# A change to a kernel

A Trainium2 kernel in raw Bass. Each change is traced through the code before it is run; then its result is given, and at the end why.

## The inputs

The reference program's inputs, by name, type and shape:

~~~text
L0_attn_resid: float32 [2, 1024, 128]
L0_attn_norm_w: float32 [128]
L0_attn_skip_w: float32 [256, 128]
L0_attn_in_w: float32 [256, 128]
L0_attn_conv_w: float32 [256, 1, 4]
L0_attn_conv_b: float32 [256]
L0_attn_Wd1: float32 [64, 256]
L0_attn_Wd2_w: float32 [256, 64]
L0_attn_Wd2_b: float32 [256]
L0_attn_WB: float32 [16, 256]
L0_attn_WC: float32 [16, 256]
L0_attn_A_log: float32 [256, 16]
L0_attn_W_D: float32 [256]
L0_attn_out_w: float32 [128, 256]
L0_ffn_Wqkv: float32 [6, 128, 3072]
L0_ffn_q_scale: float32 [6, 64]
L0_ffn_k_scale: float32 [6, 64]
L0_ffn_Wo: float32 [6, 1024, 128]
L0_ffn_ln_g: float32 [6, 128]
L0_ffn_ln_b: float32 [6, 128]
L0_ffn_W1: float32 [6, 128, 682]
L0_ffn_b1: float32 [6, 682]
L0_ffn_W2: float32 [6, 341, 128]
L0_ffn_b2: float32 [6, 128]
L0_c: float32 [2, 128]
L0_wmod: float32 [128, 768]
~~~

## The kernel

This version passes the check below. Parts that the changes do not touch are left out, as marked.

~~~python
from contextlib import ExitStack
import numpy as np
import concourse.bass as bass
from concourse import mybir
F32 = mybir.dt.float32
BF16 = mybir.dt.bfloat16
ALU = mybir.AluOpType
ACT = mybir.ActivationFunctionType
AX = mybir.AxisListType
P = 128
B, L, D = 2, 1024, 128
T = B * L
TILES = T // P
CH = 512
NCH = T // CH
E, N, DDELTA, DCONV = 256, 16, 64, 4
HALVES = E // P
EPS = 1e-5
DEPTH, HEADS, DH, WIN = 6, 16, 64, 32
INNER = HEADS * DH
PAIRS = HEADS // 2
STEP = 256
STEPS = T // STEP
PER_LAYER = PAIRS * STEPS
DI = int(D * 4 * 2 / 3)
MT = [(0, 128), (128, 128), (256, DI - 256)]
PAD = WIN
NEG = -1e30
LN_SCALE = 2.0 ** 16
NVEC = 9
def wait(eng, sem, value):
    if isinstance(value, int) and value <= 0:
        return
    eng.wait_ge(sem, value)
def load_exp_ln(nc, act):
    act.add_instruction(mybir.InstLoadActFuncSet(name=nc.get_next_instruction_name(), act_func_set_id=6))
def stand(eng, sem):
    eng.sem_inc(sem, 1)
def bcast_last(ap, n):
    return ap.unsqueeze(len(ap.shape)).to_broadcast(list(ap.shape) + [n])
def mamba_block(nc, d, keep):
    with ExitStack() as ctx:
        def sb(name, shape, dt=F32):
            return ctx.enter_context(nc.sbuf_tensor(name, shape, dt))
        def sem(name):
            return ctx.enter_context(nc.semaphore(name))
        XT, XRES, XS, MOD, ident, ones, epsc = (keep[k] for k in ("XT", "XRES", "XS", "MOD", "ident", "ones", "epsc"))
        ps = keep["ps"]
        x_in = sb("x_in", [P, TILES, D])
        H1 = sb("H1", [P, T])
        XN = sb("XN", [P, T])
        scr = sb("scr", [P, 10, L])
        XP = sb("XP", [P, HALVES, B, L + DCONV - 1])
        XC = sb("XC", [P, HALVES, T])
        DL = sb("DL", [P, HALVES, T])
        U = sb("U", [P, HALVES, T])
        SK = sb("SK", [P, HALVES, T])
        T1 = sb("T1", [DDELTA, T])
        mid_t = sb("mid_t", [2 * N, T], BF16)
        BCS = sb("BCS", [6 * N, T], BF16)
        SEL = sb("SEL", [6 * N, 2 * N, P], BF16)
        w_in = sb("w_in", [P, E])
        w_skip = sb("w_skip", [P, E])
        w_cat = sb("w_cat", [P, HALVES, DDELTA + 2 * N])
        w_d2 = sb("w_d2", [DDELTA, E])
        w_out = sb("w_out", [P, HALVES, D])
        w_mod = sb("w_mod", [P, 6 * D])
        cT = sb("cT", [P, B])
        cols = sb("cols", [P, HALVES, 3 + DCONV])
        norm_w = sb("norm_w", [P, 1])
        a_log = sb("a_log", [P, HALVES, N])
        a_neg = sb("a_neg", [P, HALVES, N])
        gtmp = sb("gtmp", [P, 2, 2, B])
        flat = scr[:].rearrange("p a b -> p (a b)")
        def role(k, c):
            return flat[:, (k * NCH + c) * CH:(k * NCH + c + 1) * CH]
        BCF = U[0:2 * N, 0, :]
        R1 = U[0:2 * N, 1, :]
        AE = [scr[:, 0, :], scr[:, 1, :]]
        BB = [scr[:, 2, :], scr[:, 3, :]]
        DU = [scr[:, 4, :], scr[:, 5, :]]
        HS = [scr[:, 6, :], scr[:, 7, :]]
        HC = [scr[:, 8, :], scr[:, 9, :]]
        ld_x, ld_w = sem("ld_x"), sem("ld_w")
        s_sel, s_const, s_id0, s_id, s_pads = sem("s_sel"), sem("s_const"), sem("s_id0"), sem("s_id"), sem("s_pads")
        s_silu_c, s_mod, s_mod_sb, s_modf = sem("s_silu_c"), sem("s_mod"), sem("s_mod_sb"), sem("s_modf")
        s_xtp, s_xt = sem("s_xtp"), sem("s_xt")
        mean_ps, cen, sq, var_ps, std, rstd, z, hh = (sem("n_" + k) for k in
                                                      ("mean_ps", "cen", "sq", "var_ps", "std", "rstd", "z", "h"))
        r_sq, r_ps, r_std, r_rstd, xn = (sem("r_" + k) for k in ("sq", "ps", "std", "rstd", "xn"))
        pj_ps, pj = sem("pj_ps"), sem("pj")
        conv, xc = sem("conv"), sem("xc")
        cat_ps, t1c, bcf, hi, r1, midc, lo = (sem(k) for k in ("cat_ps", "t1c", "bcf", "hi", "r1", "midc", "lo"))
        dl_ps, sp_abs, sp_exp, sp_ln, relu_d, delta, u_done = (
            sem(k) for k in ("dl_ps", "sp_abs", "sp_exp", "sp_ln", "relu_d", "delta", "u_done"))
        s_aexp, s_aneg = sem("s_aexp"), sem("s_aneg")
        b_ps, b_sb, c_ps, ae, du, scan, hc, yacc = (
            sem(k) for k in ("b_ps", "b_sb", "c_ps", "ae", "du", "scan", "hc", "yacc"))
        y_d, y_g, o_ps, o_h, x_new = (sem(k) for k in ("y_d", "y_g", "o_ps", "o_h", "x_new"))
        m2_ps, cen2, sq2, v2_ps, std2, rstd2, z2, h2 = (sem("m2_" + k) for k in
                                                        ("mean_ps", "cen", "sq", "var_ps", "std", "rstd", "z", "h"))
        kept, xs_ready = sem("kept"), sem("xs_ready")
        loads = [
            (w_mod[:], d["wmod"]), (cT[:], d["cT"]),
            (w_in[:], d["in_wT"]), (w_skip[:], d["skip_wT"]), (norm_w[:], d["norm_w"]),
            (cols[:], d["cols"]), (w_cat[:], d["w_cat"]), (w_d2[:], d["Wd2T"]), (a_log[:], d["A_log"]),
            (w_out[:], d["out_wT"]),
        ]
        all_w = 16 * len(loads)
        def chunk(t, c):
            return t[:, c * CH:(c + 1) * CH]
        def modcol(j, b):
            return MOD[:, j, b:b + 1]
        block = ctx.enter_context(nc.Block())
        @block.sync
        def _(sp):
            sp.dma_start(x_in[:], d["x"]).then_inc(ld_x, 16)
            for dst, src in loads:
                sp.dma_start(dst, src).then_inc(ld_w, 16)
            sp.wait_ge(ld_x, 16)
            sp.wait_ge(ld_w, all_w)
        @block.tensor
        def _(pe):
            def layer_norm(src_ready, mean_sem, cen_sem, sq_sem, var_sem, std_sem):
                for i in range(NCH + 1):
                    if i < NCH:
                        wait(pe, src_ready, i + 1)
                        wait(pe, cen_sem, i - 1)
                        nc.tensor.matmul(ps[:, 2 + i % 2, :], ones[:], chunk(XT, i),
                                         start=True, stop=True).then_inc(mean_sem, 1)
                    if i >= 1:
                        c = i - 1
                        wait(pe, sq_sem, c + 1)
                        wait(pe, std_sem, c - 1)
                        nc.tensor.matmul(ps[:, 4 + c % 2, :], ones[:], role(1, c),
                                         start=True, stop=True).then_inc(var_sem, 1)
            pe.wait_ge(s_id, 1)
            pe.wait_ge(ld_x, 16)
            for c in range(NCH):
                wait(pe, s_xt, c - 1)
                for k in range(CH // P):
                    mm = nc.tensor.transpose(ps[:, c % 2, k * P:(k + 1) * P], x_in[:, c * 4 + k, :], ident[:])
# ... lines 143 to 145 left out
            for j in range(6):
                mm = nc.tensor.matmul(ps[:, 7, j * B:(j + 1) * B], w_mod[:, j * D:(j + 1) * D], cT[:],
                                      start=True, stop=True)
            mm.then_inc(s_mod, 1)
            pe.wait_ge(s_const, 1)
            layer_norm(s_xt, mean_ps, cen, sq, var_ps, std)
            pe.wait_ge(s_mod_sb, 1)
            for c in range(NCH):
                wait(pe, r_sq, c + 1)
                wait(pe, r_std, c - 1)
                nc.tensor.matmul(ps[:, 6 + c % 2, :], ones[:], role(1, c), start=True, stop=True).then_inc(r_ps, 1)
            for c in range(NCH):
                pe.wait_ge(xn, c + 1)
                for k in range(4):
                    q = 4 * c + k
                    if c < 2:
                        pe.wait_ge(xn, NCH)
                    wait(pe, pj, q - 7)
                    w = (w_in, w_skip)[k // 2]
                    nc.tensor.matmul(ps[:, q % 8, :], w[:, (k % 2) * P:(k % 2 + 1) * P], chunk(XN, c),
                                     start=True, stop=True).then_inc(pj_ps, 1)
            pe.wait_ge(pj, 4 * NCH)
            pe.wait_ge(xc, HALVES * B)
            for c in range(NCH):
                for h in range(HALVES):
                    mm = nc.tensor.matmul(ps[0:DDELTA + 2 * N, c, :], w_cat[:, h, :], chunk(XC[:, h, :], c),
                                          start=(h == 0), stop=(h == HALVES - 1))
                mm.then_inc(cat_ps, 1)
            for n in range(NCH * HALVES):
                c, h = n // 2, n % 2
                wait(pe, t1c, c + 1)
                wait(pe, relu_d, n - 3)
                wait(pe, sp_abs, n - 3)
                nc.tensor.matmul(ps[:, 4 + n % 4, :], w_d2[:, h * P:(h + 1) * P], chunk(T1, c),
                                 start=True, stop=True).then_inc(dl_ps, 1)
            def spread(row, bank, b):
                for k in range(2):
                    mm = nc.tensor.matmul(ps[:, bank + k, :], SEL[:, row, :],
                                          BCS[:, b * L + k * CH:b * L + (k + 1) * CH], start=True, stop=True)
                return mm
            def spread_b(b, n):
                wait(pe, b_sb, b * N + n)
                spread(n, 0, b).then_inc(b_ps, 1)
            def state(b, n, first=False, ahead=True, last=False):
                if ahead:
                    spread_b(b, n + 2)
                wait(pe, hc, (b * N + n) * HALVES)
                spread(n + N, 2, b).then_inc(c_ps, 1)
                for h in range(HALVES):
                    pe.wait_ge(hc, (b * N + n) * HALVES + h + 1)
                    if first:
                        wait(pe, y_d, b * HALVES)
                    for k in range(2):
                        mm = nc.tensor.matmul(ps[:, 4 + 2 * h + k, :], ident[:], HC[h][:, k * CH:(k + 1) * CH],
                                              start=first, stop=last, skip_group_check=True)
                    mm.then_inc(yacc, 1)
            pe.wait_ge(lo, 1)
            pe.wait_ge(s_sel, 4)
            pe.wait_ge(sp_abs, NCH * HALVES)
            pe.wait_ge(relu_d, NCH * HALVES)
            for b in range(B):
                spread_b(b, 0)
                spread_b(b, 1)
                state(b, 0, first=True)
                with pe.Fori(1, N - 2) as n:
                    state(b, n)
                state(b, N - 2, ahead=False)
                state(b, N - 1, ahead=False, last=True)
            for c in range(NCH):
                pe.wait_ge(y_g, 2 * (c // 2) + 2)
                if c == 0:
                    pe.wait_ge(y_g, 2 * B)
                for h in range(HALVES):
                    mm = nc.tensor.matmul(ps[:, c, :], w_out[:, h, :], chunk(XC[:, h, :], c),
                                          start=(h == 0), stop=(h == HALVES - 1))
                mm.then_inc(o_ps, 1)
            pe.wait_ge(x_new, NCH)
            layer_norm(x_new, m2_ps, cen2, sq2, v2_ps, std2)
        @block.scalar
        def _(act):
            def layer_norm(cen_sem, sq_sem, var_sem, std_sem):
                for i in range(NCH + 1):
                    if i < NCH:
                        act.wait_ge(cen_sem, i + 1)
                        nc.scalar.activation(role(1, i), role(0, i), ACT.Square).then_inc(sq_sem, 1)
                    if i >= 1:
                        c = i - 1
                        act.wait_ge(var_sem, c + 1)
                        nc.scalar.activation(role(2, c), ps[:, 4 + c % 2, :], ACT.Sqrt,
                                             bias=epsc[:]).then_inc(std_sem, 1)
            act.wait_ge(ld_w, all_w)
            nc.scalar.activation(cT[:], cT[:], ACT.Silu).then_inc(s_silu_c, 1)
            for c in range(NCH):
                act.wait_ge(s_xtp, c + 1)
                nc.scalar.copy(chunk(XT, c), ps[:, c % 2, :]).then_inc(s_xt, 1)
            act.wait_ge(s_const, 1)
            layer_norm(cen, sq, var_ps, std)
# ... lines 243 to 254 left out
            for q in range(4 * NCH):
                c, k = q // 4, q % 4
                act.wait_ge(pj_ps, q + 1)
                if k < 2:
                    dst = XP[:, k, c // 2, DCONV - 1 + (c % 2) * CH:DCONV - 1 + (c % 2 + 1) * CH]
                    nc.scalar.copy(dst, ps[:, q % 8, :]).then_inc(pj, 1)
                else:
                    nc.scalar.activation(chunk(SK[:, k - 2, :], c), ps[:, q % 8, :], ACT.Silu).then_inc(pj, 1)
            for n in range(HALVES * B):
# ... lines 264 to 266 left out
                nc.scalar.activation(v, v, ACT.Silu).then_inc(xc, 1)
            nc.scalar.activation(a_neg[:], a_log[:], ACT.Exp).then_inc(s_aexp, 1)
            for c in range(NCH):
                act.wait_ge(cat_ps, c + 1)
                nc.scalar.copy(chunk(T1, c), ps[0:DDELTA, c, :]).then_inc(t1c, 1)
                nc.scalar.copy(chunk(BCF, c), ps[DDELTA:DDELTA + 2 * N, c, :]).then_inc(bcf, 1)
            NS = NCH * HALVES
            for n in range(NS):
                c, h = n // 2, n % 2
                act.wait_ge(dl_ps, n + 1)
                nc.scalar.activation(role(0, n), ps[:, 4 + n % 4, :], ACT.Abs, bias=cols[:, h, 1:2]).then_inc(sp_abs, 1)
            for n in range(NS):
                act.wait_ge(sp_abs, n + 1)
                nc.scalar.activation(role(0, n), role(0, n), ACT.Exp, scale=-1.0).then_inc(sp_exp, 1)
            for n in range(NS):
                act.wait_ge(sp_exp, n + 1)
                nc.scalar.activation(role(0, n), role(0, n), ACT.Ln, bias=1.0).then_inc(sp_ln, 1)
            def copy_b(b, n, par):
                act.wait_ge(b_ps, b * N + n + 1)
                wait(act, du, (b * N + n - 1) * HALVES)
                nc.scalar.copy(BB[par], ps[:, 0:2, :].rearrange("p a b -> p (a b)")).then_inc(b_sb, 1)
            def decay(b, n, h):
                t = (b * N + n) * HALVES + h
                wait(act, scan, t - 1)
                nc.scalar.activation(AE[h], DL[:, h, b * L:(b + 1) * L], ACT.Exp,
                                     scale=a_neg[:, h, bass.ds(n, 1)]).then_inc(ae, 1)
            act.wait_ge(delta, NS)
            act.wait_ge(u_done, HALVES)
            act.wait_ge(s_aneg, 1)
            for b in range(B):
                def two(m, b=b, last=False):
                    for dn in range(2):
                        if not (last and dn == 1):
                            copy_b(b, 2 * m + dn + 1, 1 - dn)
                        for h in range(HALVES):
                            decay(b, 2 * m + dn, h)
                copy_b(b, 0, 0)
                two(0)
                with act.Fori(1, N // 2 - 1) as m:
                    two(m)
                two(N // 2 - 1, last=True)
            layer_norm(cen2, sq2, v2_ps, std2)
            for c in range(NCH):
                act.wait_ge(h2, c + 1)
                nc.scalar.copy(XS[0:D // 2, c // 2, PAD + (c % 2) * CH:PAD + (c % 2 + 1) * CH],
                               XT[0:D // 2, c * CH:(c + 1) * CH]).then_inc(xs_ready, 1)
        @block.vector
        def _(dve):
            def layer_norm(mean_sem, cen_sem, std_sem, rstd_sem, z_sem):
                for i in range(NCH + 2):
                    if i < NCH:
                        dve.wait_ge(mean_sem, i + 1)
                        nc.vector.tensor_tensor(role(0, i), chunk(XT, i), ps[:, 2 + i % 2, :],
                                                ALU.subtract).then_inc(cen_sem, 1)
                    if i >= 1 and i - 1 < NCH:
                        c = i - 1
                        dve.wait_ge(std_sem, c + 1)
                        nc.vector.reciprocal(role(2, c), role(2, c)).then_inc(rstd_sem, 1)
                        dve.wait_ge(rstd_sem, c + 1)
                        dve.wait_ge(cen_sem, c + 1)
                        nc.vector.tensor_tensor(role(3, c), role(0, c), role(2, c), ALU.mult).then_inc(z_sem, 1)
            dve.wait_ge(s_mod, 1)
            nc.vector.tensor_copy(MOD[:].rearrange("p j b -> p (j b)"), ps[:, 7, 0:6 * B]).then_inc(s_mod_sb, 1)
            dve.wait_ge(s_mod_sb, 1)
            for i, j in enumerate((1, 4)):
                nc.vector.tensor_scalar(MOD[:, j, :], MOD[:, j, :], 1.0, None, ALU.add).then_inc(s_modf, 1)
            for i, j in enumerate((2, 5)):
                nc.vector.tensor_scalar(gtmp[:, i, 0, :], MOD[:, j, :], 0.0, 2.0, ALU.is_ge, ALU.mult).then_inc(s_modf, 1)
                nc.vector.scalar_tensor_tensor(gtmp[:, i, 1, :], MOD[:, j, :], -1.0, MOD[:, j, :],
                                               ALU.mult, ALU.max).then_inc(s_modf, 1)
            dve.wait_ge(s_modf, 6)
            nc.vector.tensor_scalar(gtmp[:, :, 1, :], gtmp[:, :, 1, :], 0.25, None, ALU.max).then_inc(s_modf, 1)
            dve.wait_ge(s_modf, 7)
            for i, j in enumerate((2, 5)):
                nc.vector.scalar_tensor_tensor(MOD[:, j, :], gtmp[:, i, 0, :], -1.0, gtmp[:, i, 1, :],
                                               ALU.add, ALU.mult).then_inc(s_modf, 1)
            layer_norm(mean_ps, cen, std, rstd, z)
            for c in range(NCH):
# ... lines 345 to 348 left out
                nc.vector.scalar_tensor_tensor(chunk(XN, c), chunk(H1, c), norm_w[:, 0:1], role(2, c),
                                               ALU.mult, ALU.mult).then_inc(xn, 1)
            G = HALVES * B
            for k in range(DCONV):
                for n in range(G):
                    h, b = n % 2, n // 2
                    o = XC[:, h, b * L:(b + 1) * L]
                    tap = DCONV - 1 - k
                    src = XP[:, h, b, tap:tap + L]
                    w = cols[:, h, 3 + tap:4 + tap]
                    if k == 0:
                        dve.wait_ge(pj, 4 * (2 * b + 2))
                        dve.wait_ge(s_pads, 2)
                        nc.vector.tensor_scalar(o, src, w, cols[:, h, 0:1], ALU.mult, ALU.add).then_inc(conv, 1)
                    else:
                        dve.wait_ge(conv, G * (k - 1) + n + 1)
                        nc.vector.scalar_tensor_tensor(o, src, w, o, ALU.mult, ALU.add).then_inc(conv, 1)
            dve.wait_ge(s_aexp, 1)
            nc.vector.tensor_scalar(a_neg[:], a_neg[:], -1.0, None, ALU.mult).then_inc(s_aneg, 1)
            dve.wait_ge(bcf, NCH)
            nc.vector.tensor_copy(BCS[0:2 * N, :], BCF).then_inc(hi, 1)
            dve.wait_ge(hi, 1)
            nc.vector.tensor_tensor(R1, BCF, BCS[0:2 * N, :], ALU.subtract).then_inc(r1, 1)
            dve.wait_ge(r1, 1)
            nc.vector.tensor_copy(mid_t[:], R1).then_inc(midc, 1)
            dve.wait_ge(midc, 1)
            nc.vector.tensor_copy(BCS[2 * N:4 * N, :], mid_t[:])
            nc.vector.tensor_tensor(BCS[4 * N:6 * N, :], R1, mid_t[:], ALU.subtract).then_inc(lo, 1)
            for n in range(NCH * HALVES):
                c, h = n // 2, n % 2
                dve.wait_ge(sp_abs, n + 1)
                nc.vector.tensor_scalar(chunk(DL[:, h, :], c), ps[:, 4 + n % 4, :], cols[:, h, 1:2], 0.0,
                                        ALU.add, ALU.max).then_inc(relu_d, 1)
            for n in range(NCH * HALVES):
                c, h = n // 2, n % 2
                dve.wait_ge(relu_d, n + 1)
                dve.wait_ge(sp_ln, n + 1)
                v = chunk(DL[:, h, :], c)
                nc.vector.tensor_tensor(v, v, role(0, n), ALU.add).then_inc(delta, 1)
            dve.wait_ge(delta, NCH * HALVES)
            dve.wait_ge(lo, 1)
            for h in range(HALVES):
                nc.vector.tensor_tensor(U[:, h, :], DL[:, h, :], XC[:, h, :], ALU.mult).then_inc(u_done, 1)
            def do_scan(b, n, h):
                t = (b * N + n) * HALVES + h
                dve.wait_ge(ae, t + 1)
                dve.wait_ge(du, t + 1)
                wait(dve, hc, t - 1)
                nc.vector.tensor_tensor_scan(HS[h], AE[h], DU[h], 0.0, ALU.mult, ALU.add).then_inc(scan, 1)
            def do_hc(b, n, h):
                t = (b * N + n) * HALVES + h
                dve.wait_ge(scan, t + 1)
                dve.wait_ge(c_ps, b * N + n + 1)
                wait(dve, yacc, t - 1)
                nc.vector.tensor_tensor(HC[h], HS[h], ps[:, 2:4, :].rearrange("p a b -> p (a b)"),
                                        ALU.mult).then_inc(hc, 1)
            for b in range(B):
                def one(n, b=b):
                    do_scan(b, n, 1)
                    do_hc(b, n, 0)
                    do_scan(b, n + 1, 0)
                    do_hc(b, n, 1)
                do_scan(b, 0, 0)
                one(0)
                with dve.Fori(1, N - 1) as n:
                    one(n)
                do_scan(b, N - 1, 1)
                do_hc(b, N - 1, 0)
                do_hc(b, N - 1, 1)
                for h in range(HALVES):
                    dve.wait_ge(yacc, (b + 1) * N * HALVES - 1 + h)
                    v = XC[:, h, b * L:(b + 1) * L]
                    nc.vector.scalar_tensor_tensor(v, v, cols[:, h, 2:3],
                                                   ps[:, 4 + 2 * h:6 + 2 * h, :].rearrange("p a b -> p (a b)"),
                                                   ALU.mult, ALU.add).then_inc(y_d, 1)
            for c in range(NCH):
                dve.wait_ge(o_ps, c + 1)
                nc.vector.tensor_tensor(chunk(H1, c), chunk(H1, c), ps[:, c, :], ALU.add).then_inc(o_h, 1)
                dve.wait_ge(o_h, c + 1)
                nc.vector.scalar_tensor_tensor(chunk(XT, c), chunk(H1, c), modcol(2, c // 2), chunk(XT, c),
                                               ALU.mult, ALU.add).then_inc(x_new, 1)
            dve.wait_ge(x_new, NCH)
            layer_norm(m2_ps, cen2, std2, rstd2, z2)
            dve.wait_ge(s_pads, 2)
            for c in range(NCH):
                dve.wait_ge(h2, c + 1)
                n = CH - c % 2
                nc.vector.tensor_copy(XS[D // 2:D, c // 2, PAD + 1 + (c % 2) * CH:PAD + 1 + (c % 2) * CH + n],
                                      XT[D // 2:D, c * CH:c * CH + n]).then_inc(xs_ready, 1)
        @block.gpsimd
        def _(pool):
            nc.gpsimd.memset(ident[:], 0.0).then_inc(s_id0, 1)
            pool.wait_ge(s_id0, 1)
            nc.gpsimd.affine_select(out=ident[:], in_=ident[:], compare_op=ALU.not_equal, fill=1.0, base=0,
                                    pattern=[[-1, P]], channel_multiplier=1).then_inc(s_id, 1)
            nc.gpsimd.memset(ones[:], 1.0 / D)
            nc.gpsimd.memset(epsc[:], EPS).then_inc(s_const, 1)
            nc.gpsimd.memset(XP[:, :, :, 0:DCONV - 1], 0.0).then_inc(s_pads, 1)
            nc.gpsimd.memset(XS[:, :, 0:PAD + 1], 0.0).then_inc(s_pads, 1)
            nc.gpsimd.memset(SEL[:], 0.0).then_inc(s_sel, 1)
            for k in range(3):
                pool.wait_ge(s_sel, k + 1)
                nc.gpsimd.affine_select(out=SEL[:], in_=SEL[:], compare_op=ALU.not_equal, fill=1.0, base=-2 * N * k,
                                        pattern=[[-1, 2 * N], [0, P]], channel_multiplier=1).then_inc(s_sel, 1)
            def modulate(z_sem, out, j_scale, j_shift, out_sem):
                for c in range(NCH):
                    pool.wait_ge(z_sem, c + 1)
                    nc.gpsimd.tensor_scalar(chunk(out, c), role(3, c), modcol(j_scale, c // 2), modcol(j_shift, c // 2),
                                            ALU.mult, ALU.add).then_inc(out_sem, 1)
            pool.wait_ge(s_modf, 9)
            modulate(z, H1, 1, 0, hh)
            def drive(b, n, par, h):
                t = (b * N + n) * HALVES + h
                pool.wait_ge(b_sb, b * N + n + 1)
                wait(pool, scan, t - 1)
                nc.gpsimd.tensor_tensor(DU[h], U[:, h, b * L:(b + 1) * L], BB[par], ALU.mult).then_inc(du, 1)
            def gate(b, h):
                pool.wait_ge(y_d, b * HALVES + h + 1)
                v = XC[:, h, b * L:(b + 1) * L]
                nc.gpsimd.tensor_tensor(v, v, SK[:, h, b * L:(b + 1) * L], ALU.mult).then_inc(y_g, 1)
            for b in range(B):
                def two(m, b=b):
                    for dn in range(2):
                        for h in range(HALVES):
                            drive(b, 2 * m + dn, dn, h)
                if b > 0:
                    for h in range(HALVES):
                        gate(b - 1, h)
                pool.wait_ge(u_done, HALVES)
                two(0)
                with pool.Fori(1, N // 2) as m:
                    two(m)
            for h in range(HALVES):
                gate(B - 1, h)
            for c in range(NCH):
                pool.wait_ge(x_new, c + 1)
                nc.gpsimd.tensor_copy(chunk(XRES, c), chunk(XT, c)).then_inc(kept, 1)
            pool.wait_ge(kept, NCH)
            pool.wait_ge(cen2, NCH)
            modulate(z2, XT, 4, 3, h2)
def transformer_block(nc, d, keep):
    with ExitStack() as ctx:
        def sb(name, shape, dt=F32):
            return ctx.enter_context(nc.sbuf_tensor(name, shape, dt))
        def sem(name):
            return ctx.enter_context(nc.semaphore(name))
        XT, XRES, XS, MOD, ident, ones, epsc = (keep[k] for k in ("XT", "XRES", "XS", "MOD", "ident", "ones", "epsc"))
        ps = keep["ps"]
        W = sb("W", [P, PAIRS, 3, P])
        WO = sb("WO", [P, PAIRS, D])
        W1 = sb("W1", [P, 2 * DI])
        W2 = sb("W2", [P, 3, D])
        VEC = sb("VEC", [P, NVEC, DEPTH])
        CUR = sb("CUR", [P, NVEC])
        QKS = sb("QKS", [P, DEPTH, 2, DH])
        QK4 = sb("QK4", [P, 2, 2, DH])
        TC = sb("TC", [P, L // P, 2 * P])
        TS = sb("TS", [P, L // P, 2 * P])
        MASK = sb("MASK", [P, 2, 2, P])
        lnb = sb("lnb", [P, 1])
        QKT = sb("QKT", [P, 2, B, PAD + L])
        V = sb("V", [P, TILES, 4, DH + 1])
        OT = sb("OT", [P, NCH, PAIRS, CH])
        RAW = sb("RAW", [P, 2, 8, DH])
        SQ = sb("SQ", [P, 2, 8, DH])
        PC = sb("PC", [P, 2, 8, DH])
        PS = sb("PS", [P, 2, 8, DH])
        QK = sb("QK", [P, 2, 8, DH])
        SS = sb("SS", [P, 2, 8])
        RN = sb("RN", [P, 2, 8])
        SM = sb("SM", [P, 2, 4, DH])
        MX = sb("MX", [P, 2, 4])
        PR = sb("PR", [P, 2, 2, P])
        PT = sb("PT", [P, 2, 2, P])
        RC = sb("RC", [P, 2, 4])
        ON = sb("ON", [P, 2, 4, DH])
        OUT = sb("OUT", [P, TILES, D])
# ... lines 526 to 538 left out
        NCONST = 5 + 3
        qkv_dram = d["Wqkv"].rearrange("l p (t i m) -> l p i t m", t=3, i=PAIRS)
        wo_dram = d["Wo"].rearrange("l (i p) m -> l p i m", p=P)
        def tokens(c):
            return slice(c * CH, (c + 1) * CH)
        def xs_cols(c):
            return XS[:, c // 2, PAD + (c % 2) * CH:PAD + (c % 2 + 1) * CH]
        def scratch(c, k):
            return OT[:, c, k, :]
        block = ctx.enter_context(nc.Block())
        @block.sync
        def _(sp):
            sp.wait_ge(s_vz, 1)
            sp.dma_start(VEC[:, 0:3, :], d["vec3"]).then_inc(ld_c, 16)
            for part in range(2):
                for m, (lo_, size) in enumerate(MT):
                    sp.dma_start(VEC[0:size, 3 + 3 * part + m, :],
                                 d["b1T"][part * DI + lo_:part * DI + lo_ + size, :]).then_inc(ld_c, 16)
            sp.dma_start(QKS[:], d["qks"]).then_inc(ld_c, 16)
            sp.dma_start(MASK[:].rearrange("p a b c -> p (a b c)"), d["mask"]).then_inc(ld_c, 16)
            def load_pair(l, i):
                sp.dma_start(W[:, i, :, :], qkv_dram[l, :, i]).then_inc(w_qkv, 16)
            def load_tables():
                sp.dma_start(TC[:], d["tcos"]).then_inc(w_tab, 16)
                sp.dma_start(TS[:], d["tsin"]).then_inc(w_tab, 16)
            def load_w1(l):
                sp.dma_start(W1[:], d["W1"][l]).then_inc(w_1, 16)
            def load_w2(l):
                sp.dma_start(W2[:, 0:2, :], d["W2"][l, 0:256, :].rearrange("(k p) m -> p k m", p=P)).then_inc(w_2, 16)
                sp.dma_start(W2[0:DI - 256, 2, :], d["W2"][l, 256:DI, :]).then_inc(w_2, 16)
            load_tables()
            for i in range(PAIRS):
                load_pair(0, i)
            sp.dma_start(WO[:], wo_dram[0]).then_inc(w_o, 16)
            load_w1(0)
            load_w2(0)
            with sp.Fori(1, DEPTH) as l:
                with sp.Fori(0, PAIRS) as i:
                    sp.wait_ge(qkv_ps, (l - 1) * PER_LAYER + i * STEPS + STEPS)
                    load_pair(l, i)
                sp.wait_ge(prods, l * PER_LAYER)
                load_tables()
                sp.wait_ge(wo_ps, l * NCH)
                sp.dma_start(WO[:], wo_dram[l]).then_inc(w_o, 16)
                sp.wait_ge(w1_ps, l * NCH * 3)
                load_w1(l)
                sp.wait_ge(w2_ps, l * NCH)
                load_w2(l)
            for c in range(NCH):
                sp.wait_ge(fcp, c + 1)
                sp.dma_start(d["out"][:, 4 * c:4 * c + 4, :], OUT[:, 4 * c:4 * c + 4, :]).then_inc(stored, 16)
            sp.wait_ge(stored, 16 * NCH)
            sp.wait_ge(w_qkv, 16 * PAIRS * DEPTH)
            sp.wait_ge(w_tab, 32 * DEPTH)
            sp.wait_ge(w_o, 16 * DEPTH)
            sp.wait_ge(w_1, 16 * DEPTH)
            sp.wait_ge(w_2, 32 * DEPTH)
        class Step:
            def __init__(self, eng, l, i, s, lag, head, tail):
                self.eng, self.head = eng, head
                self.before = s - lag
                self.on = not (head and s < lag) and not (tail and s >= lag)
                self.s = (s - lag) % STEPS
                self.pair = i + (s - lag) // STEPS
                self.n = l * PER_LAYER + i * STEPS + (s - lag)
                self.par = (s - lag) % 2
            def made(self, sem):
                self.eng.wait_ge(sem, self.n + 1)
            def freed(self, sem, ago):
                if not (self.head and self.before < ago):
                    self.eng.wait_ge(sem, self.n - ago + 1)
        def layer_steps(eng, l, run, between=()):
            for s in range(STEPS):
                run(0, s, True, False)
            with eng.Fori(1, PAIRS) as i:
                for s in range(STEPS):
                    run(i, s, False, False)
            for s in range(5):
                run(PAIRS, s, False, True)
                if s < len(between):
                    between[s]()
        def slot_quad(j):
            return (j % 4) // 2, (j // 4) * 2 + j % 2
        @block.tensor
        def _(pe):
            with pe.Fori(0, DEPTH) as l:
                def run(i, s, head, tail):
                    def at(lag):
                        return Step(pe, l, i, s, lag, head, tail)
# ... lines 628 to 723 left out
                def mean(c):
                    pe.wait_ge(xs_top, NCH * l + c + 1)
                    pe.wait_ge(xs_bot, NCH * l + c + 1)
                    if c >= 1:
                        pe.wait_ge(cen, NCH * l + c)
                    nc.tensor.matmul(ps[:, 2, :], ones[:], xs_cols(c), start=True, stop=True).then_inc(mean_ps, 1)
                def var(c):
                    pe.wait_ge(fsq, NCH * l + c + 1)
                    if c >= 1:
                        pe.wait_ge(std, NCH * l + c)
                    nc.tensor.matmul(ps[:, 3, :], ones[:], scratch(c, 1), start=True, stop=True).then_inc(var_ps, 1)
                def up(c):
                    if c == 0:
# ... lines 737 to 739 left out
                    for m, (m0, size) in enumerate(MT):
# ... lines 741 to 745 left out
                        nc.tensor.matmul(ps[0:size, 6 + bank, :], W1[:, DI + m0:DI + m0 + size], scratch(c, 3),
                                         start=True, stop=True).then_inc(w1_ps, 1)
                def down(c):
                    if c == 0:
                        pe.wait_ge(w_2, 32 * (l + 1))
                    if c >= 2:
                        pe.wait_ge(x2, NCH * l + c - 1)
                    pe.wait_ge(hid, 3 * NCH * l + 3 * c + 3)
                    for m, (m0, size) in enumerate(MT):
                        mm = nc.tensor.matmul(ps[:, c % 2, :], W2[0:size, m, :], scratch(c, 4 + m)[0:size, :],
                                              start=(m == 0), stop=(m == 2))
                    mm.then_inc(w2_ps, 1)
# ... lines 758 to 783 left out
        def _(act):
            act.wait_ge(s_lnb, 1)
            act.sem_inc(ns_top, 1)
            with act.Fori(0, DEPTH) as l:
                load_exp_ln(nc, act)
                def run(i, s, head, tail):
                    def at(lag):
                        return Step(act, l, i, s, lag, head, tail)
# ... lines 792 to 828 left out
                    if t.on:
                        t.made(oT_ps)
                        col = (t.s % 2) * STEP
                        nc.scalar.copy(OT[:, t.s // 2, t.pair, col:col + STEP], ps[:, 3, 2 * P:4 * P]).then_inc(oT, 1)
                    t = at(3)
                    if t.on:
                        t.made(sub)
                        t.freed(pT_ps, 2)
                        nc.scalar.activation(PR[:, t.par, :, :].rearrange("p h q -> p (h q)"),
                                             SM[:, t.par, :, :].rearrange("p a d -> p (a d)"), ACT.Exp).then_inc(pr, 1)
                layer_steps(act, l, run)
                def top(c, ready, made):
                    act.wait_ge(ready, NCH * l + c + 1)
                    nc.scalar.copy(xs_cols(c)[0:D // 2, :], XT[0:D // 2, tokens(c)]).then_inc(made, 1)
                def square(c):
                    act.wait_ge(cen, NCH * l + c + 1)
                    nc.scalar.activation(scratch(c, 1), scratch(c, 0), ACT.Square).then_inc(fsq, 1)
                def deviation(c):
                    act.wait_ge(var_ps, NCH * l + c + 1)
                    nc.scalar.activation(scratch(c, 2), ps[:, 3, :], ACT.Sqrt, bias=epsc[:]).then_inc(std, 1)
                def affine(c):
                    act.wait_ge(z, NCH * l + c + 1)
                    nc.scalar.activation(scratch(c, 3), scratch(c, 7), ACT.Identity, scale=CUR[:, 0:1],
                                         bias=CUR[:, 1:2]).then_inc(xg, 1)
                def gelu(c):
                    for m, (m0, size) in enumerate(MT):
                        act.wait_ge(w1_ps, 3 * NCH * l + 3 * c + m + 1)
                        dst = scratch(c, (7, 0, 1)[m])[0:size, :]
                        nc.scalar.activation(dst, ps[0:size, 6 + (3 * c + m) % 2, :], ACT.Gelu,
                                             bias=CUR[0:size, 6 + m:7 + m]).then_inc(gel, 1)
# ... lines 859 to 883 left out
            for c in range(NCH):
                act.wait_ge(fT_ps, c + 1)
                nc.scalar.copy(OUT[:, 4 * c:4 * c + 4, :].rearrange("p k m -> p (k m)"), ps[:, 4 + c, :]).then_inc(fcp, 1)
        @block.vector
        def _(dve):
            dve.wait_ge(ld_c, 16 * 9)
            dve.sem_inc(ns_bot, 1)
            with dve.Fori(0, DEPTH) as l:
                dve.wait_ge(ns_bot, NCH * l + 1)
                nc.vector.tensor_copy(CUR[:], VEC[:, :, l]).then_inc(cur, 1)
                def run(i, s, head, tail):
                    def at(lag):
                        return Step(dve, l, i, s, lag, head, tail)
                    t = at(5)
                    if t.on:
# ... lines 899 to 904 left out
                        nc.vector.tensor_tensor(ON[:, t.par, :, :], o[:, :, 0:DH],
                                                bcast_last(RC[:, t.par, :], DH), ALU.mult).then_inc(on, 1)
                    t = at(1)
                    if t.on:
# ... lines 909 to 916 left out
                        nc.vector.tensor_tensor(PS[:, t.par, :, :].rearrange("p (k a) d -> p k (a d)", k=2), src,
                                                TS[:, k0:k0 + 2, :], ALU.mult).then_inc(prods, 1)
                    t = at(3)
                    if t.on:
# ... lines 921 to 923 left out
                        nc.vector.scalar_tensor_tensor(
                            SM[:, t.par, :, :].rearrange("p (h a) d -> p h (a d)", h=2),
                            ps[:, 4:6, 0:P], float(np.sqrt(DH)), MASK[:, first, :, :],
                            ALU.mult, ALU.add).then_inc(sm, 1)
                        t.made(sm)
                        t.freed(sub, 2)
                        nc.vector.tensor_reduce(MX[:, t.par, :], SM[:, t.par, :, :], AX.X, ALU.max).then_inc(mx, 1)
                    t = at(0)
                    if t.on:
                        t.made(sq)
                        t.freed(rn, 2)
                        nc.vector.tensor_reduce(SS[:, t.par, :], SQ[:, t.par, :, :], AX.X, ALU.add).then_inc(ss, 1)
                        t.made(ss)
                        nc.vector.tensor_scalar(SS[:, t.par, :], SS[:, t.par, :], 1e-24, None, ALU.max).then_inc(ssm, 1)
                layer_steps(dve, l, run)
                def add_attn(c):
                    dve.wait_ge(wo_ps, NCH * l + c + 1)
                    nc.vector.tensor_tensor(XT[:, tokens(c)], XT[:, tokens(c)], ps[:, c % 2, :],
                                            ALU.add).then_inc(x1, 1)
                def late(c, ready, made):
                    dve.wait_ge(ready, NCH * l + c + 1)
                    n = CH - c % 2
                    nc.vector.tensor_copy(XS[D // 2:D, c // 2, PAD + 1 + (c % 2) * CH:PAD + 1 + (c % 2) * CH + n],
                                          XT[D // 2:D, c * CH:c * CH + n]).then_inc(made, 1)
                def centre(c):
                    dve.wait_ge(xs_top, NCH * l + c + 1)
                    dve.wait_ge(xs_bot, NCH * l + c + 1)
                    dve.wait_ge(mean_ps, NCH * l + c + 1)
                    nc.vector.tensor_tensor(scratch(c, 0), xs_cols(c), ps[:, 2, :], ALU.subtract).then_inc(cen, 1)
                def normal(c):
                    dve.wait_ge(std, NCH * l + c + 1)
                    nc.vector.reciprocal(scratch(c, 2), scratch(c, 2)).then_inc(rstd, 1)
                    dve.wait_ge(rstd, NCH * l + c + 1)
                    dve.wait_ge(cen, NCH * l + c + 1)
                    nc.vector.tensor_tensor(scratch(c, 7), scratch(c, 0), scratch(c, 2), ALU.mult).then_inc(z, 1)
                def hidden(c):
                    for m, (m0, size) in enumerate(MT):
                        dve.wait_ge(gel, 3 * NCH * l + 3 * c + m + 1)
                        nc.vector.scalar_tensor_tensor(
                            scratch(c, 4 + m)[0:size, :], ps[0:size, 4 + (3 * c + m) % 2, :], CUR[0:size, 3 + m:4 + m],
                            scratch(c, (7, 0, 1)[m])[0:size, :], ALU.add, ALU.mult).then_inc(hid, 1)
                def add_ffn(c):
                    dve.wait_ge(w2_ps, NCH * l + c + 1)
                    nc.vector.scalar_tensor_tensor(XT[:, tokens(c)], ps[:, c % 2, :], CUR[:, 2:3], XT[:, tokens(c)],
                                                   ALU.add, ALU.add).then_inc(x2, 1)
                add_attn(0)
                late(0, x1, xs_bot)
# ... lines 971 to 999 left out
            for c in range(NCH):
                dve.wait_ge(ns_top, NCH * DEPTH + 1)
                dve.wait_ge(ns_bot, NCH * DEPTH + 1)
                nc.vector.scalar_tensor_tensor(XT[:, tokens(c)], XT[:, tokens(c)], MOD[:, 5, c // 2:c // 2 + 1],
                                               XRES[:, tokens(c)], ALU.mult, ALU.add).then_inc(fin, 1)
        @block.gpsimd
        def _(pool):
            nc.gpsimd.memset(VEC[:], 0.0).then_inc(s_vz, 1)
            nc.gpsimd.memset(V[:, :, :, DH:DH + 1], 1.0).then_inc(s_ones, 1)
            nc.gpsimd.memset(QKT[:, :, :, 0:PAD], 0.0).then_inc(s_ones, 1)
            nc.gpsimd.memset(lnb[:], float(np.log(LN_SCALE) / 2)).then_inc(s_lnb, 1)
            pool.wait_ge(ld_c, 16 * 9)
            with pool.Fori(0, DEPTH) as l:
                for h in range(2):
                    ins = nc.gpsimd.tensor_copy(QK4[:, :, h, :], QKS[:, l, :, :])
                ins.then_inc(q4, 1)
                pool.wait_ge(q4, l + 1)
                pool.wait_ge(w_tab, 32 * (l + 1))
                for tab in (TC, TS):
                    nc.gpsimd.tensor_tensor(tab[:], tab[:],
                                            QK4[:].rearrange("p x h d -> p (x h d)").unsqueeze(1).to_broadcast([P, L // P, 2 * P]),
                                            ALU.mult).then_inc(tabs, 1)
                def run(i, s, head, tail):
                    def at(lag):
                        return Step(pool, l, i, s, lag, head, tail)
                    t = at(1)
                    if t.on:
                        t.made(prods)
                        t.freed(qkT_ps, 2)
                        hd = DH // 2
                        nc.gpsimd.tensor_tensor(QK[:, t.par, :, 0:hd], PC[:, t.par, :, 0:hd], PS[:, t.par, :, hd:DH],
                                                ALU.add)
                        nc.gpsimd.tensor_tensor(QK[:, t.par, :, hd:DH], PC[:, t.par, :, hd:DH], PS[:, t.par, :, 0:hd],
                                                ALU.add).then_inc(rot, 1)
                    t = at(3)
                    if t.on:
                        t.made(mx)
                        nc.gpsimd.tensor_tensor(SM[:, t.par, :, :], SM[:, t.par, :, :],
                                                bcast_last(MX[:, t.par, :], DH), ALU.subtract).then_inc(sub, 1)
                    t = at(1)
                    if t.on:
                        t.made(rot)
                        t.made(rn)
                        nc.gpsimd.tensor_tensor(QK[:, t.par, :, :], QK[:, t.par, :, :], bcast_last(RN[:, t.par, :], DH),
                                                ALU.mult).then_inc(qk, 1)
                layer_steps(pool, l, run)
def adaln_kernel(nc, d):
    with ExitStack() as ctx:
        def sb(name, shape, dt=F32):
            return ctx.enter_context(nc.sbuf_tensor(name, shape, dt))
        keep = {
# ... lines 1051 to 1057 left out
            "ps": ctx.enter_context(nc.psum_tensor("ps", [P, 8, CH], F32)),
# ... lines 1059 to 1078 left out
def score_mask():
    q = np.arange(P)[:, None] % WIN
    c = np.arange(2 * WIN)[None, :]
    ok = (c >= q) & (c <= q + WIN)
    m = np.where(ok, 0.0, NEG).astype(np.float32)
    m = np.broadcast_to(m[:, None, None, None, :], (P, 2, 2, 2, 2 * WIN)).copy()
    m[0:WIN, 1, :, 0, 0:WIN] = NEG
    return m.reshape(P, -1)
def kernel(**inputs):
# ... lines 1088 to 1092 left out
    def give(name, a):
        a = np.ascontiguousarray(a)
        arrays["in_" + name] = a
        return nc.dram_tensor("in_" + name, a.shape, _mybir.dt.from_np(a.dtype), kind="ExternalInput").ap()
# ... lines 1097 to 1100 left out
    def halves(v):
        return v.reshape(HALVES, P, -1).transpose(1, 0, 2)
# ... lines 1103 to 1126 left out
    d["out"] = nc.dram_tensor("out", (TILES, P, D), F32, kind="ExternalOutput").ap().rearrange("n p m -> p n m")
# ... lines 1128 to 1131 left out
~~~

## The check

Each version is built for the chip and then run in the instruction-level simulator with its race detector on. The run must end, and the outputs must be finite and agree with the reference within bounds. A version can fail by a data race, a semaphore race, a deadlock, NaN or inf, wrong values, a read of memory that it has not written, or a refusal by the build. The simulator fills memory that was never written with NaN and refuses most reads of bytes that still belong to an earlier tile.

## Change 1, to the kernel above

~~~diff
--- before.py
+++ after.py
@@ -76,11 +76,12 @@
             return flat[:, (k * NCH + c) * CH:(k * NCH + c + 1) * CH]
         BCF = U[0:2 * N, 0, :]
         R1 = U[0:2 * N, 1, :]
-        AE = [scr[:, 0, :], scr[:, 1, :]]
-        BB = [scr[:, 2, :], scr[:, 3, :]]
         DU = [scr[:, 4, :], scr[:, 5, :]]
         HS = [scr[:, 6, :], scr[:, 7, :]]
         HC = [scr[:, 8, :], scr[:, 9, :]]
+        BQ = [scr[:, 0, :], scr[:, 1, :], scr[:, 2, :], scr[:, 3, :]]
+        AEP = ps[:, 0:2, :].rearrange("p a b -> p (a b)")
+        B_rows = nc.dram_tensor("B_rows", (N, T), F32).ap()
         ld_x, ld_w = sem("ld_x"), sem("ld_w")
         s_sel, s_const, s_id0, s_id, s_pads = sem("s_sel"), sem("s_const"), sem("s_id0"), sem("s_id"), sem("s_pads")
         s_silu_c, s_mod, s_mod_sb, s_modf = sem("s_silu_c"), sem("s_mod"), sem("s_mod_sb"), sem("s_modf")
@@ -94,8 +95,9 @@
         dl_ps, sp_abs, sp_exp, sp_ln, relu_d, delta, u_done = (
             sem(k) for k in ("dl_ps", "sp_abs", "sp_exp", "sp_ln", "relu_d", "delta", "u_done"))
         s_aexp, s_aneg = sem("s_aexp"), sem("s_aneg")
-        b_ps, b_sb, c_ps, ae, du, scan, hc, yacc = (
-            sem(k) for k in ("b_ps", "b_sb", "c_ps", "ae", "du", "scan", "hc", "yacc"))
+        c_ps, ae, du, scan, hc, yacc = (
+            sem(k) for k in ("c_ps", "ae", "du", "scan", "hc", "yacc"))
+        b_out, b_in = sem("b_out"), sem("b_in")
         y_d, y_g, o_ps, o_h, x_new = (sem(k) for k in ("y_d", "y_g", "o_ps", "o_h", "x_new"))
         m2_ps, cen2, sq2, v2_ps, std2, rstd2, z2, h2 = (sem("m2_" + k) for k in
                                                         ("mean_ps", "cen", "sq", "var_ps", "std", "rstd", "z", "h"))
@@ -119,6 +121,25 @@
                 sp.dma_start(dst, src).then_inc(ld_w, 16)
             sp.wait_ge(ld_x, 16)
             sp.wait_ge(ld_w, all_w)
+            sp.wait_ge(bcf, NCH)
+            sp.dma_start(B_rows, BCF[0:N, :]).then_inc(b_out, 16)
+            sp.wait_ge(b_out, 16)
+            def fetch(b, n, k):
+                src = B_rows[bass.ds(n, 1), b * L:(b + 1) * L].to_broadcast([P, L])
+                sp.dma_start(BQ[k], src).then_inc(b_in, 16)
+            sp.wait_ge(sp_ln, NCH * HALVES)
+            sp.wait_ge(delta, NCH * HALVES)
+            for n in range(4):
+                fetch(0, n, n)
+            with sp.Fori(1, N // 4) as m:
+                for k in range(4):
+                    sp.wait_ge(du, (4 * m + (k - 3)) * HALVES)
+                    fetch(0, 4 * m + k, k)
+            with sp.Fori(0, N // 4) as m:
+                for k in range(4):
+                    sp.wait_ge(du, (4 * m + (N + k - 3)) * HALVES)
+                    fetch(1, 4 * m + k, k)
+            sp.wait_ge(b_in, 16 * B * N)
         @block.tensor
         def _(pe):
             def layer_norm(src_ready, mean_sem, cen_sem, sq_sem, var_sem, std_sem):
@@ -183,12 +204,7 @@
                     mm = nc.tensor.matmul(ps[:, bank + k, :], SEL[:, row, :],
                                           BCS[:, b * L + k * CH:b * L + (k + 1) * CH], start=True, stop=True)
                 return mm
-            def spread_b(b, n):
-                wait(pe, b_sb, b * N + n)
-                spread(n, 0, b).then_inc(b_ps, 1)
-            def state(b, n, first=False, ahead=True, last=False):
-                if ahead:
-                    spread_b(b, n + 2)
+            def state(b, n, first=False, last=False):
                 wait(pe, hc, (b * N + n) * HALVES)
                 spread(n + N, 2, b).then_inc(c_ps, 1)
                 for h in range(HALVES):
@@ -204,13 +220,10 @@
             pe.wait_ge(sp_abs, NCH * HALVES)
             pe.wait_ge(relu_d, NCH * HALVES)
             for b in range(B):
-                spread_b(b, 0)
-                spread_b(b, 1)
                 state(b, 0, first=True)
-                with pe.Fori(1, N - 2) as n:
+                with pe.Fori(1, N - 1) as n:
                     state(b, n)
-                state(b, N - 2, ahead=False)
-                state(b, N - 1, ahead=False, last=True)
+                state(b, N - 1, last=True)
             for c in range(NCH):
                 pe.wait_ge(y_g, 2 * (c // 2) + 2)
                 if c == 0:
@@ -281,30 +294,20 @@
             for n in range(NS):
                 act.wait_ge(sp_exp, n + 1)
                 nc.scalar.activation(role(0, n), role(0, n), ACT.Ln, bias=1.0).then_inc(sp_ln, 1)
-            def copy_b(b, n, par):
-                act.wait_ge(b_ps, b * N + n + 1)
-                wait(act, du, (b * N + n - 1) * HALVES)
-                nc.scalar.copy(BB[par], ps[:, 0:2, :].rearrange("p a b -> p (a b)")).then_inc(b_sb, 1)
             def decay(b, n, h):
                 t = (b * N + n) * HALVES + h
-                wait(act, scan, t - 1)
-                nc.scalar.activation(AE[h], DL[:, h, b * L:(b + 1) * L], ACT.Exp,
+                wait(act, scan, t)
+                nc.scalar.activation(AEP, DL[:, h, b * L:(b + 1) * L], ACT.Exp,
                                      scale=a_neg[:, h, bass.ds(n, 1)]).then_inc(ae, 1)
             act.wait_ge(delta, NS)
             act.wait_ge(u_done, HALVES)
             act.wait_ge(s_aneg, 1)
             for b in range(B):
-                def two(m, b=b, last=False):
-                    for dn in range(2):
-                        if not (last and dn == 1):
-                            copy_b(b, 2 * m + dn + 1, 1 - dn)
-                        for h in range(HALVES):
-                            decay(b, 2 * m + dn, h)
-                copy_b(b, 0, 0)
-                two(0)
-                with act.Fori(1, N // 2 - 1) as m:
-                    two(m)
-                two(N // 2 - 1, last=True)
+                for h in range(HALVES):
+                    decay(b, 0, h)
+                with act.Fori(1, N) as n:
+                    for h in range(HALVES):
+                        decay(b, n, h)
             layer_norm(cen2, sq2, v2_ps, std2)
             for c in range(NCH):
                 act.wait_ge(h2, c + 1)
@@ -394,7 +397,7 @@
                 dve.wait_ge(ae, t + 1)
                 dve.wait_ge(du, t + 1)
                 wait(dve, hc, t - 1)
-                nc.vector.tensor_tensor_scan(HS[h], AE[h], DU[h], 0.0, ALU.mult, ALU.add).then_inc(scan, 1)
+                nc.vector.tensor_tensor_scan(HS[h], AEP, DU[h], 0.0, ALU.mult, ALU.add).then_inc(scan, 1)
             def do_hc(b, n, h):
                 t = (b * N + n) * HALVES + h
                 dve.wait_ge(scan, t + 1)
@@ -457,27 +460,27 @@
                                             ALU.mult, ALU.add).then_inc(out_sem, 1)
             pool.wait_ge(s_modf, 9)
             modulate(z, H1, 1, 0, hh)
-            def drive(b, n, par, h):
+            def drive(b, n, k, h):
                 t = (b * N + n) * HALVES + h
-                pool.wait_ge(b_sb, b * N + n + 1)
+                pool.wait_ge(b_in, 16 * (b * N + n + 1))
                 wait(pool, scan, t - 1)
-                nc.gpsimd.tensor_tensor(DU[h], U[:, h, b * L:(b + 1) * L], BB[par], ALU.mult).then_inc(du, 1)
+                nc.gpsimd.tensor_tensor(DU[h], U[:, h, b * L:(b + 1) * L], BQ[k], ALU.mult).then_inc(du, 1)
             def gate(b, h):
                 pool.wait_ge(y_d, b * HALVES + h + 1)
                 v = XC[:, h, b * L:(b + 1) * L]
                 nc.gpsimd.tensor_tensor(v, v, SK[:, h, b * L:(b + 1) * L], ALU.mult).then_inc(y_g, 1)
             for b in range(B):
-                def two(m, b=b):
-                    for dn in range(2):
+                def four(m, b=b):
+                    for dn in range(4):
                         for h in range(HALVES):
-                            drive(b, 2 * m + dn, dn, h)
+                            drive(b, 4 * m + dn, dn, h)
                 if b > 0:
                     for h in range(HALVES):
                         gate(b - 1, h)
                 pool.wait_ge(u_done, HALVES)
-                two(0)
-                with pool.Fori(1, N // 2) as m:
-                    two(m)
+                four(0)
+                with pool.Fori(1, N // 4) as m:
+                    four(m)
             for h in range(HALVES):
                 gate(B - 1, h)
             for c in range(NCH):
~~~

### Trace

1. Hunks in order.
 - Names: `AE` and `BB` go. `BQ` is four slots on `scr` rows 0 to 3, `AEP` is PSUM banks 0 and 1, and `B_rows` is a DRAM tensor (16, 2048).
 - Semaphores: `b_ps` and `b_sb` go; `b_out` and `b_in` come.
 - SP: stores `BCF[0:N, :]` to `B_rows`, then makes 32 broadcast fetches into `BQ`.
 - PE: `spread_b` is removed; banks 0 and 1 are no longer written in the scan phase.
 - ACT: `copy_b` is removed; `decay` writes `AEP` and waits `scan` at t.
 - DVE: the scan reads `AEP`.
 - Pool: `drive` waits `b_in` and reads `BQ[k]`; `four` replaces `two`.

2. Operands. `AEP` is F32, 1024 elements over two banks, written by ACT and read by DVE. Both may use PSUM, and F32 is a 4-byte dtype. The scan has one PSUM input (`AEP`) and one SBUF input (`DU[h]`), so it stays within one PSUM tensor input. Pool reads only `U` and `BQ`, both SBUF. The fetch source has shape [1, 1024] broadcast to [128, 1024] and a destination of the same shape, F32 on both sides, so SP needs no cast. SBUF use does not change. Two semaphores replace two.

3. Does `AEP` keep its order? `decay` for t=0 has no wait on `scan`; t=1 waits `scan` 1; t=31 waits 31; batch 1 starts at t=32 and waits 32. The scan of t waits `ae` t+1. So write t follows scan t-1, and scan t follows write t. Earlier users of banks 0 and 1 are the `cat_ps` matmuls, which ACT read itself through `t1c` and `bcf`. ACT has since waited `delta` 8, whose chain needs `dl_ps`, whose last matmuls wait `t1c` 4. The last `BCF` copy is covered too: ACT waits `u_done`, and DVE waited `bcf` 4 before `hi` and hence `u_done`. The next PE writer of bank 0 is the `o_ps` group, after `y_g` 4, which follows `y_d`, `yacc`, `hc` and every scan. Those lines close the bank.

4. With `spread_b` removed, what else did its waits order? `state(0, 0)` first writes banks 2 and 3, last read by ACT for `BCF`; `pe.wait_ge(lo, 1)` follows `bcf` 4. Banks 4 to 7 are covered by `sp_abs` 8 and `relu_d` 8. `c_ps` reuse still waits `hc` 2n. PE trips are 0, then 1..14, then 15, making 16. ACT does 0 and then 1..15.

5. Does `BQ` collide with the `role` tiles? `role(0, n)` for n=0..7 covers elements 0 to 4095, exactly rows 0 to 3. ACT writes them through `sp_ln`, and DVE reads them for `delta`. SP waits `sp_ln` 8 and `delta` 8 before the first fetch. Older `role(1, c)` readers precede that chain. This closes.

6. Slot reuse. `fetch(0, 4m+k, k)` waits `du` (4m+k-3)*2. At m=1, k=0 it waits 2, the drives of n=0, which used slot 0. At m=3, k=3 it waits 24, through n=11. Batch 1, m=0, k=0 waits 26, through n=12, the last slot 0 user; m=3, k=3 waits 56, through global state 27, where slot 3 was last used. All correct. No cycle appears either: four fetches run before any `du` wait, and the fetch of state 16 needs only `du` 26, which batch 0 supplies.

7. `B_rows`. The store precedes the fetches, with `sp.wait_ge(b_out, 16)` between them. Only one DMA is on that semaphore, so 16 means all data has landed. The read of DRAM is ordered.

8. The source of that store: `BCF = U[0:2 * N, 0, :]`. SP waits `bcf` 4, so ACT has written it. Who overwrites it? DVE writes `R1` in `U[.., 1, ..]`, a different half. Then `nc.vector.tensor_tensor(U[:, h, :], DL[:, h, :], XC[:, h, :], ALU.mult)` with h=0 overwrites partitions 0 to 15 of `U[:, 0, :]`, the very bytes the DMA reads.

9. Is that write ordered after the DMA read? DVE waits before it: `delta` 8 and `lo` 1. `lo` comes from DVE's own chain off `bcf`. `delta` comes from DVE after its own `relu_d` and after `sp_ln`, which comes from ACT, fed by PE's `dl_ps`. None of these waits on SP, `b_out` or `b_in`. The only `b_out` wait is SP's own. ACT, PE and Pool also do not touch it before `u_done`. So `bcf` 4 releases both SP's DMA and DVE's chain, and nothing joins them before the overwrite. In time many instructions usually separate them, but that is not an order; the Trainium skill on DMA names the completion semaphore as the ordering available. The read and the write of `U[0:16, 0, :]` are unordered.

10. `b_in`, shared by the fetches. At the start four DMAs are in flight, each adding 16. `drive(0, 0, ..)` waits 16. The Trainium skill on DMA says that two DMAs in flight on one semaphore let a later one's engine completions fill the count for an earlier one. So the wait at 16 can be met with part of `BQ[0]` not landed, and likewise 32 and 48. The later reuse waits on `du` do not serialise the fetches, since several remain in flight. This is a second weakness, of the semaphore kind, dependent on how completions interleave. Pool meets it after `u_done`, later than the overwrite in step 8.

11. Remaining places. Later `role` writes by DVE in the second `layer_norm` follow `x_new`, behind all `du` and scans. The final `drive` waits 512, the total of 32 fetches, so the fetches are all landed by then. `DU` reuse waits `scan` t-1 as before.

12. Weighing. Indices, banks and slots hold. The missing order between the SP store's read of `BCF` and DVE's write of `U[:, 0, :]` exists on every schedule and comes earlier than the first `b_in` wait. The `b_in` sharing ranks second. Forecast: a data race on `U`, with a semaphore race as the alternative.

Verdict before the run: it fails with a data race (chance of passing: 8 in 100).

### Result

The version failed with a data race.

~~~text
RaceCondition: Single-core race (core 0)
WRITE(U) without proper synchronization with prior op READ(U) that updates b_out to 16, but this WRITE only waited on b_out >= 0. The prior op is SDMA packets on HWDGE queue of SP (qSPDynamicHW) engines 0,1,2,3,4,5,6,7,8,9,10,11,12,13,14,15 (#11 on engine 0).
Prior Instruction I-66 :  SP DMACopy wait:S[bcf]>=4 out=[dt.float32@B_rows_set:[[2048, 16], [1, 2048]]] in=[dt.float32@U_set:[[4096, 16], [1, 2048]]] queue=qSPDynamicHW mode=Copy oob_is_err=True cce_op=AluOpType.bypass single_packet=False ant_dge_precooked=True  update:S[b_out]+=16
Current Instruction I-850 : DVE TensorTensor wait:S[lo]>=1 out=[dt.float32@U_set:[[4096, 128], [1, 2048]]] in=[dt.float32@DL_set:[[4096, 128], [1, 2048]], dt.float32@XC_set:[[4096, 128], [1, 2048]]] op=AluOpType.mult  update:S[u_done]++1
~~~

## Trying a fix

Steps 8 and 9 found it: the U read is I-66, SP's B_rows store; the write is I-850, U[:, 0, :], waiting lo 1 and b_out 0. DVE must wait b_out 16. Step 10's shared b_in is the same slip in the fetches: each BQ slot needs its own semaphore.

~~~diff
--- before.py
+++ after.py
@@ -98,5 +98,5 @@
         c_ps, ae, du, scan, hc, yacc = (
             sem(k) for k in ("c_ps", "ae", "du", "scan", "hc", "yacc"))
-        b_out, b_in = sem("b_out"), sem("b_in")
+        b_out, b_in = sem("b_out"), [sem("b_in%d" % k) for k in range(4)]
         y_d, y_g, o_ps, o_h, x_new = (sem(k) for k in ("y_d", "y_g", "o_ps", "o_h", "x_new"))
         m2_ps, cen2, sq2, v2_ps, std2, rstd2, z2, h2 = (sem("m2_" + k) for k in
@@ -127,5 +127,5 @@
             def fetch(b, n, k):
                 src = B_rows[bass.ds(n, 1), b * L:(b + 1) * L].to_broadcast([P, L])
-                sp.dma_start(BQ[k], src).then_inc(b_in, 16)
+                sp.dma_start(BQ[k], src).then_inc(b_in[k], 16)
             sp.wait_ge(sp_ln, NCH * HALVES)
             sp.wait_ge(delta, NCH * HALVES)
@@ -140,5 +140,6 @@
                     sp.wait_ge(du, (4 * m + (N + k - 3)) * HALVES)
                     fetch(1, 4 * m + k, k)
-            sp.wait_ge(b_in, 16 * B * N)
+            for k in range(4):
+                sp.wait_ge(b_in[k], 4 * B * N)
         @block.tensor
         def _(pe):
@@ -391,4 +392,5 @@
             dve.wait_ge(delta, NCH * HALVES)
             dve.wait_ge(lo, 1)
+            dve.wait_ge(b_out, 16)
             for h in range(HALVES):
                 nc.vector.tensor_tensor(U[:, h, :], DL[:, h, :], XC[:, h, :], ALU.mult).then_inc(u_done, 1)
@@ -463,5 +465,5 @@
             def drive(b, n, k, h):
                 t = (b * N + n) * HALVES + h
-                pool.wait_ge(b_in, 16 * (b * N + n + 1))
+                pool.wait_ge(b_in[k], 4 * (b * N + n - k + 4))
                 wait(pool, scan, t - 1)
                 nc.gpsimd.tensor_tensor(DU[h], U[:, h, b * L:(b + 1) * L], BQ[k], ALU.mult).then_inc(du, 1)
~~~

The b_out wait puts I-850 after the whole store, and SP needs nothing later from DVE to issue it, so no cycle forms. Each b_in[k] receives eight fetches; the du wait before a refill follows Pool's wait on the previous one. State n = 4m + k waits for 16(4b + m + 1), ending at 128. Three more semaphores are needed. The remaining risk is a fault in the PSUM scan or the broadcast fetch hidden by the first race. Chance of passing: 88 in 100.

The patched version passed the check.

The run confirms that the patched version passes; it was not run on a chip. The patch cures the race on `U`, and DVE gives up only computing the `U` products while the store is in flight. Every broadcast fetch is kept. The `b_in[k]` hunks were never tested apart from the `b_out` wait, so their need rests on step 10's argument, not on a run. The shared `b_in` is not quite the same slip as the missing `b_out` wait: there Pool does wait, but the increments of another fetch can fill the count. The check reports no other place that needs mending.

## Why change 1 failed

The Trainium skill's page on DMA gives the rule: a DMA's completion semaphore, at its full count, is the ordering available, so an engine that overwrites its source has to be ordered after that count, by its own wait or through a chain of waits. In the passing kernel only DVE read `BCF`, in its chain `hi`, `r1`, `midc`, `lo`, and `dve.wait_ge(lo, 1)` closed it. A chip has no order here either, so `B_rows` could receive products; the `delta` work makes that unlikely in time (not run).

The trace in hindsight. Steps 8 and 9 decided it: the alias of `BCF` in `U`, then the search for any wait on `b_out` outside SP. Recounted: slot waits of 2, 24, 26 and 56 match the loops, 4 + 12 + 16 gives 32 fetches, and 512 is their total.

The first result bears out step 9. It does not settle step 10, because the message stops at the first fault. The patched version lacks that second weakness: each slot has its own `b_in[k]`, and a refetch waits on `du` of drives that had waited for that slot's previous fetch. Its final wait is 4 * 2 * 16 = 128 on each, eight fetches of 16. Whether the shared `b_in` alone would be flagged was not run.

To carry over. When a change adds a DMA that reads an on-chip buffer through an alias, find the next writer of those bytes under every name and check that an engine's write there is ordered after the DMA's full completion count, by its own wait or through a chain of waits.
